# A change to a kernel

A Trainium2 kernel in raw Bass. Each change is traced through the code before it is run; then its result is given, and at the end why.

## The inputs

From the reference program:

~~~python
kernel_name = 'mk_seq_preln_d1_jaxref_r8_72a439'
_drawn_inputs = setup_inputs
def setup_inputs(seed: int=0):
    np.random.seed(seed)
    _w = jnp.asarray
    def _L0_attn_setup():
        import jax, jax.numpy as jnp
        import numpy as np
        B, N, D = (4, 512, 128)
        H, F = (16, 128)
        HD = D // H
        key = jax.random.key(seed)
        k1, k2, k3, k4, k5 = jax.random.split(key, 5)
        x = jax.random.normal(k1, (B, N, D), dtype=jnp.float32)
        W_qkv = jax.random.normal(k2, (3 * D, D), dtype=jnp.float32) * np.sqrt(2.0 / D)
        proj = jax.random.normal(k3, (H, HD, F), dtype=jnp.float32) / np.sqrt(HD)
        W_out = jax.random.normal(k4, (D, D), dtype=jnp.float32) * np.sqrt(2.0 / D)
        b_out = jnp.zeros((D,), dtype=jnp.float32)
        return {'x': x, 'W_qkv': W_qkv, 'proj': proj, 'W_out': W_out, 'b_out': b_out}
    _L0_attn_in = _L0_attn_setup()
    def _L0_ffn_setup():
        import jax, jax.numpy as jnp
        import numpy as np
        EMBED_DIM = 128
        HIDDEN_DIM = 512
        NUM_EXPERTS = 8
        TOP_K = 2
        key = jax.random.key(seed)
        ks = jax.random.split(key, 4)
        std1 = float(np.sqrt(2.0 / EMBED_DIM))
        std2 = float(np.sqrt(2.0 / HIDDEN_DIM))
        x = jax.random.normal(ks[0], (1, 256, EMBED_DIM), dtype=jnp.float32)
        w_router = jax.random.normal(ks[1], (EMBED_DIM, NUM_EXPERTS), dtype=jnp.float32) * 0.02
        w1 = jax.random.normal(ks[2], (NUM_EXPERTS, EMBED_DIM, HIDDEN_DIM), dtype=jnp.float32) * std1
        b1 = jnp.zeros((NUM_EXPERTS, HIDDEN_DIM), dtype=jnp.float32)
        w2 = jax.random.normal(ks[3], (NUM_EXPERTS, HIDDEN_DIM, EMBED_DIM), dtype=jnp.float32) * std2
        b2 = jnp.zeros((NUM_EXPERTS, EMBED_DIM), dtype=jnp.float32)
        return {'x': x, 'w_router': w_router, 'w1': w1, 'b1': b1, 'w2': w2, 'b2': b2}
    _L0_ffn_in = _L0_ffn_setup()
    _d = {'L0_attn_x': _L0_attn_in['x'], 'L0_attn_W_qkv': _L0_attn_in['W_qkv'], 'L0_attn_proj': _L0_attn_in['proj'], 'L0_attn_W_out': _L0_attn_in['W_out'], 'L0_attn_b_out': _L0_attn_in['b_out'], 'L0_ffn_w_router': _L0_ffn_in['w_router'], 'L0_ffn_w1': _L0_ffn_in['w1'], 'L0_ffn_b1': _L0_ffn_in['b1'], 'L0_ffn_w2': _L0_ffn_in['w2'], 'L0_ffn_b2': _L0_ffn_in['b2']}
    _x0 = _d['L0_attn_x']
    _d['L0_attn_x'] = jax.random.normal(jax.random.fold_in(jax.random.key(seed), 1), (8, 256, 128), dtype=_x0.dtype)
    del _x0
    return _d
def setup_inputs(seed=0):
    import zlib
    import numpy as np
    out = dict(_drawn_inputs(seed))
    spreads = {'L0_attn_b_out': (0.0, 0.1), 'L0_ffn_b1': (0.0, 0.377), 'L0_ffn_b2': (0.0, 0.378)}
    factors = {}
    for name, (base, spread) in spreads.items():
        noise = np.random.default_rng([zlib.crc32(name.encode()), seed]).standard_normal(out[name].shape)
        drawn = base * np.exp(spread * noise) if base else spread * noise
        out[name] = jnp.asarray(drawn.astype(out[name].dtype))
    for name, factor in factors.items():
        out[name] = (out[name] * factor).astype(out[name].dtype)
    return out
~~~

## The kernel

This version passes the check below. Parts that the changes do not touch are left out, as marked.

~~~python
import math
from contextlib import ExitStack
import concourse.bass as bass
from concourse import mybir
F32 = mybir.dt.float32
F32R = mybir.dt.float32r
U32 = mybir.dt.uint32
ALU = mybir.AluOpType
ACT = mybir.ActivationFunctionType
AX = mybir.AxisListType
P = 128
D = 128
B, N = 8, 256
T = B * N // P
TPB = N // P
H, HD, F = 16, 8, 128
G = 4
# ... lines 18 to 25 stand in the diff
E, HID = 8, 512
C = HID // P
GT = 512
TG = GT // P
NG = T * P // GT
EPS = 1e-5
# ... lines 32 to 34 left out
CONSTS = 6
def build(nc, x, wqkvT, proj3, woT, bout, wr, wcat, b1, b2, ident, expert_no, gates_dram, out):
    with ExitStack() as ctx:
        def sb(name, shape, dt=F32):
            return ctx.enter_context(nc.sbuf_tensor(name, shape, dt))
        def ps(name, shape):
            return ctx.enter_context(nc.psum_tensor(name, shape, F32))
        def sem(name):
            return ctx.enter_context(nc.semaphore(name))
        ident_s = sb("ident_s", [P, P])
# ... lines 45 to 49 left out
        w_raw = sb("w_raw", [P, 2, 2, HID])
        w_hi = sb("w_hi", [P, 2, E, HID], F32R)
        w_lo = sb("w_lo", [P, 2, E, HID], F32R)
        b1_s = sb("b1_s", [P, E, C])
        b2_s = sb("b2_s", [D, E])
        expert_no_s = sb("expert_no_s", [P, E])
        half_neg = sb("half_neg", [P, TC])
# ... lines 57 to 62 left out
        qk_hi = sb("qk_hi", [D, 2, T * P], F32R)
        qk_lo = sb("qk_lo", [D, 2, T * P], F32R)
        v_all = sb("v_all", [P, T, D])
        v_z = sb("v_z", [P, 2, TPB, H, 2 * SLOT])
        stack = sb("stack", [KS, 2, G, 2, N], F32R)
        exps = sb("exps", [P, RING, 512])
# ... lines 69 to 75 stand in the diff
        rden = sb("rden", [P, TPB * H])
        attn = sb("attn", [P, TPB, D])
        attnT = sb("attnT", [D, N])
        stats2 = sb("stats2", [P, TPB, 6])
        mv2 = sb("mv2", [P, TPB, 2])
        rstd2 = sb("rstd2", [P, TPB])
        x1_cur = sb("x1_cur", [P, 2, TPB, D])
        xn2 = sb("xn2", [P, TPB, D])
        xn2T = v_all[:].rearrange("p t d -> p (t d)")
        lmax = sb("lmax", [P, T])
        lexp = sb("lexp", [P, T, E])
        lsum = sb("lsum", [P, T])
        probs = sb("probs", [P, T, E])
        top8 = sb("top8", [P, T, 8])
        topi = sb("topi", [P, T, 8], U32)
# ... lines 91 to 98 stand in the diff
        gate_w = exps[:, 0:2, :]
        gel_hi = qk_hi[:, 0, :].rearrange("p (a n) -> p a n", n=GT)
        gel_lo = qk_lo[:, 0, :].rearrange("p (a n) -> p a n", n=GT)
# ... lines 102 to 111 stand in the diff
        projw_in = sem("projw_in")
        gate_in = [sem("gate_in_even"), sem("gate_in_odd")]
        w_in = [sem("w_in_even"), sem("w_in_odd")]
        x_in = [sem("x_in_0"), sem("x_in_1"), sem("x_in_rest")]
        pool_set = sem("pool_set")
# ... lines 117 to 125 left out
        xnT_sb = sem("xnT_sb")
        qk_mm = sem("qk_mm")
        v_mm = sem("v_mm")
        hi_done = sem("hi_done")
        lo_done = sem("lo_done")
        v_done = sem("v_done")
        feat_mm = sem("feat_mm")
        exp_done = sem("exp_done")
        feat_done = sem("feat_done")
        feat_used = sem("feat_used")
        vz_done = sem("vz_done")
        kvT_sb = sem("kvT_sb")
        kvz_ps = sem("kvz_ps")
        kvz_sb = sem("kvz_sb")
        atT_sb = sem("atT_sb")
# ... lines 141 to 145 left out
        attnT_sb = sem("attnT_sb")
        y_mm = sem("y_mm")
        x1_done = sem("x1_done")
        x1_kept = sem("x1_kept")
        l2_stats = sem("l2_stats")
        l2_mv = sem("l2_mv")
        l2_veps = sem("l2_veps")
        l2_rstd = sem("l2_rstd")
        l2_xn = sem("l2_xn")
        xn2T_ps = sem("xn2T_ps")
        xn2T_sb = sem("xn2T_sb")
# ... lines 157 to 159 left out
        whi_done = sem("whi_done")
        wlo_done = sem("wlo_done")
# ... lines 162 to 164 left out
        shifted = sem("shifted")
# ... lines 166 to 173 left out
        down_mm = sem("down_mm")
        gated_done = sem("gated_done")
        acc_done = sem("acc_done")
# ... lines 177 to 201 stand in the diff
            with eng.Fori(2, NG) as g:
                body(g, True, True)
            body(NG, False, True)
        x1_v = x_all[:].rearrange("p (b j) d -> p b (j d)", j=TPB)
        xn2T_v = xn2T.rearrange("p (b n) -> p b n", n=N)
        block = ctx.enter_context(nc.Block())
        @block.sync
        def _(sp):
# ... lines 210 to 218 left out
            hi_v = qk_hi[:].bitcast(F32).rearrange("p s (b n) -> p s b n", n=N)
            lo_v = qk_lo[:].bitcast(F32).rearrange("p s (b n) -> p s b n", n=N)
            st = stack[:].bitcast(F32)
            def stack_batch(b, k, hi_rows, lo_rows):
                for g in range(G):
                    there = stack_first[g] if is_first(b) else stack_in[k]
                    rows = slice(32 * g, 32 * g + 32)
                    for at, src in ((0, hi_rows), (32, lo_rows), (64, hi_rows)):
                        sp.dma_start(st[at:at + 32, k, g, :, :], src[rows]).then_inc(there, 16)
            sp.dma_start(woT_s[:], woT).then_inc(consts_in, 16)
            sp.dma_start(bout_s[:], bout).then_inc(consts_in, 16)
            sp.dma_start(wr_s[:], wr).then_inc(consts_in, 16)
            sp.dma_start(expert_no_s[:], expert_no).then_inc(consts_in, 16)
            sp.dma_start(b1_s[:], b1).then_inc(consts_in, 16)
            sp.dma_start(b2_s[:], b2).then_inc(consts_in, 16)
            sp.wait_ge(hi_done, 1)
# ... lines 235 to 255 stand in the diff
                sp.wait_ge(gateT_sb, g + 1)
                if g:
                    sp.wait_ge(gate_out, 16 * g)
                sp.dma_start(gates_v[:, g, :], gate_T[:, g % 2, :]).then_inc(gate_out, 16)
            def body(g, units, tail):
                if is_first(g):
                    gates_out(0)
                if units:
                    sp.wait_ge(gate_out, g * 16 + 16)
                    sp.sem_inc(sp_met)
                for e in range(E if units else 4):
                    if units:
                        if not (isinstance(g, int) and g == 0 and e < 2):
                            sp.wait_ge(gated_done, g * E + (e - 1))
                            sp.sem_inc(sp_met)
                        sp.dma_start(gate_w[:, e % 2, :], gates_v[e:e + 1, g, :].to_broadcast((P, GT))
                                     ).then_inc(gate_in[e % 2], 16)
                    if is_first(g) and e >= 5:
                        gates_out(e - 4)
# ... lines 275 to 281 stand in the diff
        def _(pool):
            pool.memset(half_neg[:], -0.5).then_inc(pool_set, 1)
            pool.memset(euler[:], math.e).then_inc(pool_set, 1)
            pool.wait_ge(pool_set, 2)
# ... lines 286 to 289 left out
            for c in range(CH):
# ... lines 291 to 294 left out
                pool.wait_ge(pool_set, 1)
                pool.tensor_tensor(rstd[:, ts], rstd[:, ts], half_neg[:], ALU.pow).then_inc(ln_rstd, 1)
            pool.wait_ge(ln_rstd, CH)
            pool.memset(stack[96:97, 1].bitcast(F32).rearrange("p g s n -> p (g s n)"), 1.0).then_inc(ones_set, 1)
            pool.wait_ge(ones_set, 3)
            pool.memset(v_z[:], 0.0).then_inc(pool_set, 1)
            pool.memset(kv_z[:], 0.0).then_inc(pool_set, 1)
            pool.wait_ge(pool_set, 3)
            ones_at = v_z[:].rearrange("p k j (s l h) c -> p l (k j s) h c", s=2, l=2)
# ... lines 304 to 351 stand in the diff
                for e in range(1, n_experts):
                    n = 7 * g + (e - 1)
                    if is_first(g) and e == 3:
                        t0 = logits_at[1][0]
                        last = lexp[:, t0:T, :].rearrange("p t e -> p (t e)")
                        pool.wait_ge(shifted, 2)
                        pool.tensor_tensor(last, euler[:], last, ALU.pow).then_inc(lexp_done, 1)
                        x_lo_of(3)
                    pool.wait_ge(gated_done, g * E + (e + 1))
# ... lines 361 to 368 left out
        def _(dve):
# ... lines 370 to 375 left out
            def norm_of(c):
                dve.wait_ge(ln_rstd, c + 1)
                if c >= 2:
                    dve.wait_ge(xnT_ps, c - 1)
                for j in range(TC):
                    t = c * TC + j
                    dve.tensor_scalar(xn[:, c % 2, j, :], x_all[:, t, :], mv[:, t, 0:1], rstd[:, t:t + 1],
                                      ALU.subtract, ALU.mult).then_inc(ln_xn, 1)
# ... lines 384 to 403 left out
            dve.tensor_tensor(proj_st[64:96, :], proj_raw[64:96, :], proj_st[64:96, :].bitcast(F32),
                              ALU.subtract).then_inc(proj_split, 1)
            lo_of(2)
            lo_of(3)
# ... lines 408 to 419 stand in the diff
                dve.wait_ge(atok_ps, b + 1)
                dve.tensor_scalar(rden[:], by_head[:, :, HD], 1e-8, None, ALU.add).then_inc(den_done, 1)
            def rden_of(b):
                dve.wait_ge(den_done, b + 1)
                dve.reciprocal(rden[:], rden[:]).then_inc(rden_done, 1)
            def attn_of(b):
                dve.wait_ge(rden_done, b + 1)
                dve.tensor_tensor(attn[:].rearrange("p j (h d) -> p (j h) d", d=HD), by_head[:, :, 0:HD],
                                  rden[:].rearrange("p (t o) -> p t o", o=1).to_broadcast((P, TPB * H, HD)),
                                  ALU.mult).then_inc(attn_done, 1)
            def x1_of(b, k):
# ... lines 431 to 460 stand in the diff
                nonlocal step
                step += 1
                ins.then_inc(route, 1)
# ... lines 464 to 466 left out
            def shifted_of(r):
                t0, t1, bank = logits_at[r]
# ... lines 469 to 505 left out
            def body(g, units, tail):
                for u in range(UE):
# ... lines 508 to 526 left out
                    if units and c % 2 == 1:
# ... lines 528 to 535 left out
                        dve.tensor_tensor(gel_lo[:, c, :], gel[:, c, :], gel_hi[:, c, :].bitcast(F32),
                                          ALU.subtract).then_inc(glo_done, 1)
                    if u % C == 3 and (units or u == 3) and not (u == 3 and not tail):
                        q = (u - 7) // C
                        ee, n = q % E, g * E + q
                        dve.wait_ge(down_mm, g * UE + (C * q + C))
                        dve.wait_ge(gate_in[ee % 2], g * (16 * E // 2) + 16 * (q // 2 + 1))
                        if ee == 0:
                            if tail:
                                dve.wait_ge(back_ps, g)
# ... lines 546 to 552 stand in the diff
                        dve.wait_ge(back_ps, g)
                        if isinstance(g, int) and g == 1:
# ... lines 555 to 561 stand in the diff
        def _(act):
            def xnT_of(c):
# ... lines 564 to 570 stand in the diff
                         feat_ps[:, 2 * (c % 2):2 * (c % 2) + 2, :]).then_inc(hi_done, 1)
            def v_of(c):
                act.wait_ge(v_mm, c + 1)
                act.copy(v_all[:, c * TC:(c + 1) * TC, :],
                         mix_ps[:].rearrange("p (t d) -> p t d", d=D)).then_inc(v_done, 1)
            xnT_of(0)
            act.wait_ge(projw_in, 16)
            act.copy(proj_st[0:KS - 1, :], proj_raw).then_inc(proj_split, 1)
# ... lines 579 to 581 left out
            for c in range(1, CH):
                if c + 1 < CH:
                    xnT_of(c + 1)
                hi_of(c)
                if c + 1 < CH:
# ... lines 587 to 629 stand in the diff
            x_hi_of(0)
            t1 = logits_at[0][1]
            act.wait_ge(shifted, 1)
            act.activation(lexp[:, 0:t1, :], lexp[:, 0:t1, :], ACT.Exp).then_inc(lexp_done, 1)
            act.wait_ge(pool_set, 1)
            act.activation(warm[:], half_neg[:, 0:1], ACT.Gelu_apprx_tanh)
            atT_of(B - 1)
            def body(g, units, tail):
                for u in range(UE if units else 0):
                    e, c = u // C, u % C
# ... lines 640 to 653 stand in the diff
                        act.wait_ge(gelu_done, g * UE + u)
                        if not (isinstance(g, int) and g == 0 and u < 5):
                            act.wait_ge(down_mm, g * UE + (u - 4))
                        act.copy(gel_hi[:, c - 1, :], gel[:, c - 1, :]).then_inc(ghi_act, 1)
                    if is_first(g) and u - 1 in GATES_AT:
                        q = GATES_AT[u - 1]
                        act.wait_ge(gateT_ps, q + 1)
                        if q >= 2:
                            act.wait_ge(gate_out, 16 * (q - 1))
                        act.copy(gate_T[:, q % 2, :], gate_bank(q)[0:E, :]).then_inc(gateT_sb, 1)
            groups(act, body)
        @block.tensor
        def _(pe):
# ... lines 667 to 670 left out
            def xnT_of(c):
# ... lines 672 to 674 left out
                for j in range(TC):
                    mm = pe.transpose(xnT_bank(c)[:, j * P:(j + 1) * P], xn[:, c % 2, j, :], ident_s[:])
                mm.then_inc(xnT_ps, 1)
            def qk_of(c):
# ... lines 679 to 681 left out
                for s in range(2):
                    mm = pe.matmul(feat_ps[:, 2 * (c % 2) + s, :], wqkvT_s[:, s * D:(s + 1) * D], xnT[:, c % 2, :],
                                   start=True, stop=True)
                mm.then_inc(qk_mm, 1)
            def v_of(c):
                if c:
                    pe.wait_ge(v_done, c)
                for j in range(TC):
                    mm = pe.matmul(mix_ps[:, j * D:(j + 1) * D], xnT[:, c % 2, j * P:(j + 1) * P],
# ... lines 691 to 696 left out
            for c in range(1, CH):
# ... lines 698 to 700 left out
                if c + 1 < CH:
                    v_of(c)
# ... lines 703 to 710 stand in the diff
                                   proj_st[:, g * 512:(g + 1) * 512], start=True, stop=True)
                else:
                    for h in (2 * (u - 8), 2 * (u - 8) + 1):
                        mm = pe.matmul(feat_ps[:, bank, (h % 2) * N:(h % 2 + 1) * N],
# ... lines 715 to 744 stand in the diff
                for j in range(TPB):
# ... lines 746 to 799 stand in the diff
                for t in range(t0, t1):
# ... lines 801 to 816 stand in the diff
                n = g * UE + u
                if u % 2:
# ... lines 819 to 822 left out
                if c == 0 and not (isinstance(g, int) and g == 0 and e < 2):
                    pe.wait_ge(gated_done, g * E + u // C - 1)
                if isinstance(n, int) and n == C:
# ... lines 826 to 837 stand in the diff
                if units:
                    pe.wait_ge(xhi_done, g + 1)
                    pe.wait_ge(xlo_done, g + 1)
                for u in range(UE if units else 8):
# ... lines 842 to 849 left out
                    if (units and u >= LAG) or (tail and u < LAG):
                        down(g, u - LAG)
# ... lines 852 to 865 stand in the diff
                        q = GATES_AT[u]
                        pe.wait_ge(gates_done, (1, 2, 2, 3)[q])
                        if q == 1:
                            pe.wait_ge(shifted, 2)
                        if q >= 2:
                            pe.wait_ge(gateT_sb, q)
                        for t in range(TG):
                            mm = pe.transpose(gate_bank(q)[0:E, t * P:(t + 1) * P], gate[:, 4 * q + t, :], ident_s[:])
                        mm.then_inc(gateT_ps, 1)
                    if tail and u == 7:
                        if units:
                            if not (isinstance(g, int) and g == 1):
# ... lines 878 to 884 stand in the diff
                            pe.wait_ge(gated_done, g * E)
                            mm = back_of(gated[:, 1, :], False, True)
                        mm.then_inc(back_ps, 1)
            groups(pe, body)
# ... lines 889 to 921 left out
~~~

## The check

Each version is built for the chip and then run in the instruction-level simulator with its race detector on. The run must end, and the outputs must be finite and agree with the reference within bounds. A version can fail by a data race, a semaphore race, a deadlock, NaN or inf, wrong values, a read of memory that it has not written, or a refusal by the build. The simulator fills memory that was never written with NaN and refuses most reads of bytes that still belong to an earlier tile.

## Change 1, to the kernel above

~~~diff
--- before.py
+++ after.py
@@ -18,8 +18,8 @@
 HG = H // G
 KS = 97
 U = 16
-RING = 4
-FR = 8
+RING = 6
+FR = 12
 SLOT = 16
 CH = 4
 TC = T // CH
@@ -69,7 +69,7 @@
         feats = sb("feats", [P, FR, 512])
         xn = feats[:, 0:2, :].rearrange("p k (j d) -> p k j d", d=D)
         proj_raw = feats[0:KS - 1, 4:8, :].rearrange("p a n -> p (a n)")
-        xnT = exps[:, 0:2, :]
+        xnT = exps[:, 4:6, :]
         kvT = sb("kvT", [P, 2 * F])
         kv_z = sb("kv_z", [F, H, 2 * SLOT])
         atT = sb("atT", [P, 2 * N])
@@ -91,8 +91,8 @@
         topf = sb("topf", [P, T, 2])
         chosen = sb("chosen", [P, 2, T, E])
         gate = sb("gate", [P, T, E])
-        gate_T = sb("gate_T", [E, 2, GT])
-        res = sb("res", [P, TG, D])
+        gate_T = exps[0:E, 3:5, :]
+        res = exps[:, 2, :].rearrange("p (t d) -> p t d", d=D)
         gel = feats[:, 0:4, :]
         acc = feats[:, 4, :]
         gated = feats[:, 6:8, :]
@@ -102,10 +102,11 @@
         x_hi = qk_hi[:, 1, :].rearrange("p (g n) -> p g n", n=GT)
         x_lo = qk_lo[:, 1, :].rearrange("p (g n) -> p g n", n=GT)
         feat_ps = ps("feat_ps", [P, RING, 512])
-        kv_ps = ps("kv_ps", [P, 512])
-        at_ps = ps("at_ps", [P, 512])
+        sum_ps = ps("sum_ps", [P, 512])
         mix_ps = ps("mix_ps", [P, 512])
-        x_ps = ps("x_ps", [P, 512])
+        aux_ps = feat_ps[:, 2, :]
+        x_ps = feat_ps[:, 1, :]
+        hid_at = (3, 4, 5, 0)
         consts_in = sem("consts_in")
         first_in = sem("first_in")
         ones_set = sem("ones_set")
@@ -177,25 +178,20 @@
         back_ps = sem("back_ps")
         res_done = sem("res_done")
         stored = sem("stored")
-        dve_met = sem("dve_met")
-        pool_met = sem("pool_met")
         sp_met = sem("sp_met")
         stack_in = [sem("stack_in_even"), sem("stack_in_odd")]
         stack_first = [sem(f"stack_first_{g}") for g in range(G)]
-        logits_at = ((0, T - TG, kv_ps), (T - TG, T, at_ps))
+        logits_at = ((0, T - TG, aux_ps), (T - TG, T, aux_ps))
+        def used_by(n):
+            u = n % U
+            return n // U * U + (u + 1 if u < 8 else 8 + (u - 8) // 2 * 2 + 2)
         def is_first(b):
             return isinstance(b, int) and b == 0
-        def batches(eng, body):
-            body(0, 0, 0, True, False, False)
-            body(1, 1, 0, True, True, False)
-            with eng.Fori(0, B // 2 - 1) as i:
-                body(i * 2 + 2, 0, i + 1, True, True, True)
-                body(i * 2 + 3, 1, i + 1, True, True, True)
         GATES_AT = {2: 0, 18: 1, 22: 2, 28: 3}
         def xnT_bank(c):
-            return x_ps if c % 2 == 0 else kv_ps
+            return feat_ps[:, 4 + c % 2, :]
         def gate_bank(q):
-            return kv_ps if q == 0 else at_ps
+            return sum_ps if q == 0 else aux_ps
         def groups(eng, body):
             body(0, True, False)
             body(1, True, True)
@@ -235,21 +231,14 @@
             sp.wait_ge(lo_done, 1)
             for b in range(2):
                 stack_batch(b, b, hi_v[:, :, b, :], lo_v[:, :, b, :])
-            wcat_v = wcat.rearrange("(i k) p w n -> i k p w n", k=2)
-            hi_k = qk_hi[:].bitcast(F32).rearrange("p s (i k n) -> p s i k n", n=N, k=2)
-            lo_k = qk_lo[:].bitcast(F32).rearrange("p s (i k n) -> p s i k n", n=N, k=2)
-            with sp.Fori(1, B // 2) as i:
-                for k in range(2):
-                    sp.wait_ge(feat_mm, i * (2 * U) + (k - 1) * U)
-                    sp.sem_inc(sp_met)
-                    sp.wait_ge(hi_done, i + 1)
-                    sp.sem_inc(sp_met)
-                    sp.wait_ge(lo_done, i + 1)
-                    sp.sem_inc(sp_met)
-                    stack_batch(i, k, hi_k[:, :, i, k, :], lo_k[:, :, i, k, :])
-                    sp.wait_ge(wlo_done, i * 2 + (k - 1))
-                    sp.sem_inc(sp_met)
-                    sp.dma_start(w_raw[:, k, :, :], wcat_v[i, k]).then_inc(w_in[k], 16)
+            for b in range(2, B):
+                k = b % 2
+                sp.wait_ge(feat_mm, (b - 1) * U)
+                sp.wait_ge(hi_done, b // 2 + 1)
+                sp.wait_ge(lo_done, b // 2 + 1)
+                stack_batch(b, k, hi_v[:, :, b, :], lo_v[:, :, b, :])
+                sp.wait_ge(wlo_done, b - 1)
+                sp.dma_start(w_raw[:, k, :, :], wcat[b]).then_inc(w_in[k], 16)
             ot = out.rearrange("(g t p) d -> g p t d", p=P, t=TG)
             gates_v = gates_dram.rearrange("e (g n) -> e g n", n=GT)
             def gates_out(g):
@@ -275,7 +264,7 @@
                     if tail and e == 3:
                         sp.wait_ge(res_done, g)
                         sp.sem_inc(sp_met)
-                        sp.dma_start(ot[g - 1], res[:]).then_inc(stored, 16)
+                        sp.dma_start(ot[g - 1], res).then_inc(stored, 16)
             groups(sp, body)
             sp.wait_ge(stored, 16 * NG)
         @block.gpsimd
@@ -304,48 +293,51 @@
             for l in range(2):
                 pool.memset(ones_at[:, l, :, :, SLOT * l + HD], 1.0).then_inc(pool_set, 1)
             v_src = v_all[:].rearrange("p (b j) (s l h d) -> p b l (j s) h d", j=TPB, s=2, l=2, h=HG)
-            def body(b, k, r, units, tail, norm):
-                if units:
-                    pool.wait_ge(v_done, r + 1)
-                    pool.sem_inc(pool_met)
-                    if not (isinstance(b, int) and b < 2):
-                        pool.wait_ge(feat_used, b * U - (2 * U - 8))
-                        pool.sem_inc(pool_met)
-                    for l in range(2):
-                        dst = v_z[:, k, :, :, :].rearrange("p j (s l h) c -> p l (j s) h c", s=2, l=2)
-                        pool.tensor_copy(dst[:, l, :, :, SLOT * l:SLOT * l + HD], v_src[:, b, l]).then_inc(vz_done, 1)
-                if norm:
-                    pool.wait_ge(x1_done, b - 1)
-                    pool.sem_inc(pool_met)
-                    pool.wait_ge(l2_mv, b * 2 - 2)
-                    pool.sem_inc(pool_met)
-                    pool.tensor_scalar(rstd2[:], mv2[:, :, 1], EPS, None, ALU.add).then_inc(l2_veps, 1)
-                    pool.wait_ge(l2_veps, b - 1)
-                    pool.tensor_tensor(rstd2[:], rstd2[:], half_neg[:, 0:TPB], ALU.pow).then_inc(l2_rstd, 1)
-                    pool.wait_ge(l2_rstd, b - 1)
-                    pool.sem_inc(pool_met)
-                    for j in range(TPB):
-                        pool.tensor_scalar(xn2[:, j, :], x1_cur[:, k, j, :], mv2[:, j, 0:1], rstd2[:, j:j + 1],
-                                           ALU.subtract, ALU.mult).then_inc(l2_xn, 1)
-                    pool.tensor_copy(x1_v[:, b - 2, :], x1_cur[:, k].rearrange("p j d -> p (j d)")).then_inc(x1_kept, 1)
-                if is_first(b):
+            def vz_of(b):
+                k = b % 2
+                pool.wait_ge(v_done, b // 2 + 1)
+                if b >= 2:
+                    pool.wait_ge(feat_used, (b - 2) * U + 8)
+                for l in range(2):
+                    dst = v_z[:, k, :, :, :].rearrange("p j (s l h) c -> p l (j s) h c", s=2, l=2)
+                    pool.tensor_copy(dst[:, l, :, :, SLOT * l:SLOT * l + HD], v_src[:, b, l]).then_inc(vz_done, 1)
+            def norm_of(b):
+                k = b % 2
+                pool.wait_ge(x1_done, b + 1)
+                pool.wait_ge(l2_mv, b * 2 + 2)
+                pool.tensor_scalar(rstd2[:], mv2[:, :, 1], EPS, None, ALU.add).then_inc(l2_veps, 1)
+                pool.wait_ge(l2_veps, b + 1)
+                pool.tensor_tensor(rstd2[:], rstd2[:], half_neg[:, 0:TPB], ALU.pow).then_inc(l2_rstd, 1)
+                pool.wait_ge(l2_rstd, b + 1)
+                for j in range(TPB):
+                    pool.tensor_scalar(xn2[:, j, :], x1_cur[:, k, j, :], mv2[:, j, 0:1], rstd2[:, j:j + 1],
+                                       ALU.subtract, ALU.mult).then_inc(l2_xn, 1)
+                pool.tensor_copy(x1_v[:, b, :], x1_cur[:, k].rearrange("p j d -> p (j d)")).then_inc(x1_kept, 1)
+            def split_of(e):
+                k = e % 2
+                pool.wait_ge(w_in[k], e // 2 * 16 + 16)
+                pool.tensor_copy(w_hi[:, :, e, :], w_raw[:, k, :, :]).then_inc(whi_done, 1)
+                pool.wait_ge(whi_done, e + 1)
+                pool.tensor_tensor(w_lo[:, :, e, :], w_raw[:, k, :, :], w_hi[:, :, e, :].bitcast(F32),
+                                   ALU.subtract).then_inc(wlo_done, 1)
+            for b in range(B):
+                vz_of(b)
+                if b >= 2:
+                    norm_of(b - 2)
+                if b == 0:
                     pool.wait_ge(consts_in, 16 * CONSTS)
                     pool.wait_ge(ln_xn, T)
                     pool.tensor_tensor(x_all[:], x_all[:],
                                        bout_s[:].rearrange("p (o d) -> p o d", o=1).to_broadcast((P, T, D)),
                                        ALU.add).then_inc(xb_done, 1)
-                if units:
-                    pool.wait_ge(whi_done, b * 2 + 2)
-                    pool.tensor_tensor(w_lo[:, :, b, :], w_raw[:, k, :, :], w_hi[:, :, b, :].bitcast(F32),
-                                       ALU.subtract).then_inc(wlo_done, 1)
-            batches(pool, body)
+                split_of(b)
             def x_lo_of(g):
                 pool.wait_ge(xhi_done, g + 1)
                 pool.tensor_tensor(x_lo[:, g, :], xn2T[:, g * GT:(g + 1) * GT], x_hi[:, g, :].bitcast(F32),
                                    ALU.subtract).then_inc(xlo_done, 1)
             x_lo_of(0)
-            body(B, 0, B // 2, False, True, True)
-            body(B + 1, 1, B // 2, False, False, True)
+            norm_of(B - 2)
+            norm_of(B - 1)
             x_lo_of(1)
             x_lo_of(2)
             def sum_experts(g, n_experts):
@@ -408,12 +400,10 @@
             by_head = mix_ps[:].rearrange("p (t c) -> p t c", c=SLOT)
             def l2_stats_of(b, k):
                 dve.wait_ge(x1_done, b + 1)
-                dve.sem_inc(dve_met)
                 for j in range(TPB):
                     dve.bn_stats(stats2[:, j, :], x1_cur[:, k, j, :]).then_inc(l2_stats, 1)
             def l2_mv_of(b):
                 dve.wait_ge(l2_stats, b * 2 + 2)
-                dve.sem_inc(dve_met)
                 for j in range(TPB):
                     dve.bn_aggr(mv2[:, j, :], stats2[:, j, :]).then_inc(l2_mv, 1)
             def den_of(b):
@@ -431,30 +421,29 @@
                 dve.wait_ge(y_mm, b + 1)
                 dve.tensor_tensor(x1_cur[:, k].rearrange("p j d -> p (j d)"), mix_ps[:, 0:TPB * D], x1_v[:, b, :],
                                   ALU.add).then_inc(x1_done, 1)
-            def body(b, k, r, units, tail, norm):
+            for b in range(B):
                 for u in range(U):
-                    dve.wait_ge(exp_done, b * U + (u + 1))
-                    if not (isinstance(b, int) and b * U + u < FR):
-                        dve.wait_ge(feat_used, b * U + (u + 1 - FR))
-                    dve.scalar_tensor_tensor(out=feats[:, u % FR, :], in0=exps[:, u % RING, :], scalar=1.0,
-                                             in1=feat_ps[:, u % RING, :], op0=ALU.min, op1=ALU.max
+                    n = b * U + u
+                    dve.wait_ge(exp_done, n + 1)
+                    if n >= FR:
+                        dve.wait_ge(feat_used, used_by(n - FR))
+                    dve.scalar_tensor_tensor(out=feats[:, n % FR, :], in0=exps[:, n % RING, :], scalar=1.0,
+                                             in1=feat_ps[:, n % RING, :], op0=ALU.min, op1=ALU.max
                                              ).then_inc(feat_done, 1)
-                    if norm and u == 0:
-                        l2_stats_of(b - 2, k)
-                    if norm and u == 1:
+                    if b >= 2 and u == 0:
                         l2_mv_of(b - 2)
-                    if tail and u == 6:
+                    if b >= 1 and u == 4:
                         den_of(b - 1)
-                    if tail and u == 7:
+                    if b >= 1 and u == 5:
                         rden_of(b - 1)
-                    if tail and u == 8:
+                    if b >= 1 and u == 6:
                         attn_of(b - 1)
-                    if tail and u == 15:
-                        if isinstance(b, int):
+                    if b >= 1 and u == 14:
+                        if b == 1:
                             dve.wait_ge(xb_done, 1)
-                        x1_of(b - 1, 1 - k)
-            batches(dve, body)
-            l2_stats_of(B - 2, 0)
+                        x1_of(b - 1, 1 - b % 2)
+                    if b >= 1 and u == 15:
+                        l2_stats_of(b - 1, 1 - b % 2)
             l2_mv_of(B - 2)
             step = 0
             def link(ins):
@@ -546,7 +535,7 @@
                         elif not (isinstance(g, int) and g == 0 and ee < 3):
                             dve.wait_ge(acc_done, g * 7 + {1: 0, 2: -1, 7: -2}.get(ee, ee - 2))
                         dve.scalar_tensor_tensor(out=acc if ee == 0 else gated[:, ee % 2, :],
-                                                 in0=(x_ps, mix_ps)[ee % 2][:], scalar=b2_s[:, ee:ee + 1],
+                                                 in0=(x_ps, mix_ps[:])[ee % 2], scalar=b2_s[:, ee:ee + 1],
                                                  in1=gate_w[:, ee % 2, :], op0=ALU.add, op1=ALU.mult
                                                  ).then_inc(gated_done, 1)
                     if tail and u == 9:
@@ -555,7 +544,7 @@
                             dve.wait_ge(x1_kept, B)
                         else:
                             dve.wait_ge(stored, g * 16 - 16)
-                        dve.tensor_tensor(res[:].rearrange("p t d -> p (t d)"), kv_ps[:], x1_g[:, g - 1, :],
+                        dve.tensor_tensor(res.rearrange("p t d -> p (t d)"), sum_ps[:], x1_g[:, g - 1, :],
                                           ALU.add).then_inc(res_done, 1)
             groups(dve, body)
         @block.scalar
@@ -564,7 +553,7 @@
                 act.wait_ge(xnT_ps, c + 1)
                 if c >= 2:
                     act.wait_ge(v_mm, c - 1)
-                act.copy(xnT[:, c % 2, :], xnT_bank(c)[:]).then_inc(xnT_sb, 1)
+                act.copy(xnT[:, c % 2, :], xnT_bank(c)).then_inc(xnT_sb, 1)
             def hi_of(c):
                 act.wait_ge(qk_mm, c + 1)
                 act.copy(qk_hi[:, :, c * TC * P:(c + 1) * TC * P],
@@ -587,43 +576,42 @@
                     v_of(c)
             def atT_of(b):
                 act.wait_ge(feat_used, b * U + U)
-                act.copy(atT[:], at_ps[:]).then_inc(atT_sb, 1)
-            def attnT_of(b):
+                act.copy(atT[:], sum_ps[:]).then_inc(atT_sb, 1)
+            def attnT_of(b, bank):
                 act.wait_ge(attnT_ps, b + 1)
-                act.copy(attnT[:], at_ps[:, 0:N]).then_inc(attnT_sb, 1)
-            def xn2T_of(b):
+                act.copy(attnT[:], bank[:, 0:N]).then_inc(attnT_sb, 1)
+            def xn2T_of(b, bank):
                 act.wait_ge(xn2T_ps, b + 1)
-                act.copy(xn2T_v[:, b, :], at_ps[:, N:2 * N]).then_inc(xn2T_sb, 1)
-            def body(b, k, r, units, tail, norm):
+                act.copy(xn2T_v[:, b, :], bank[:, N:2 * N]).then_inc(xn2T_sb, 1)
+            def kvT_of(b):
+                act.wait_ge(feat_used, b * U + 8)
+                act.copy(kvT[:], sum_ps[:, 0:2 * F]).then_inc(kvT_sb, 1)
+            def kvz_of(b):
+                act.wait_ge(kvz_ps, b + 1)
+                src = sum_ps[:, 2 * F:4 * F].rearrange("p (s h l c) -> p l s h c", s=2, h=HG, l=2)
+                dst = kv_z[:].rearrange("p (s l h) c -> p l s h c", s=2, l=2)
+                for l in range(2):
+                    cp = act.copy(dst[:, l, :, :, SLOT * l:SLOT * l + SLOT], src[:, l])
+                cp.then_inc(kvz_sb, 1)
+            act.wait_ge(pool_set, 4)
+            for b in range(B):
                 for u in range(U):
-                    if units:
-                        act.wait_ge(feat_mm, b * U + (u + 1))
-                        act.activation(exps[:, u % RING, :], feat_ps[:, u % RING, :], ACT.Exp,
-                                       bias=-1.0).then_inc(exp_done, 1)
-                    if is_first(b) and u == 1:
+                    n = b * U + u
+                    act.wait_ge(feat_mm, n + 1)
+                    act.activation(exps[:, n % RING, :], feat_ps[:, n % RING, :], ACT.Exp,
+                                   bias=-1.0).then_inc(exp_done, 1)
+                    if b == 0 and u == 1:
                         v_of(CH - 1)
-                    if tail and u == 5:
+                    if b >= 1 and u == 5:
                         atT_of(b - 1)
-                    if norm and u == 10:
-                        xn2T_of(b - 2)
-                    if units and u in (2, 3):
-                        w = u - 2
-                        act.wait_ge(w_in[k], r * 16 + 16)
-                        act.copy(w_hi[:, w, b, :], w_raw[:, k, w, :]).then_inc(whi_done, 1)
-                    if units and u == 11:
-                        act.wait_ge(feat_used, b * U + 8)
-                        act.copy(kvT[:], kv_ps[:, 0:2 * F]).then_inc(kvT_sb, 1)
-                    if tail and u == 12:
-                        attnT_of(b - 1)
-                    if units and u == 13:
-                        act.wait_ge(kvz_ps, b + 1)
-                        src = kv_ps[:, 2 * F:4 * F].rearrange("p (s h l c) -> p l s h c", s=2, h=HG, l=2)
-                        dst = kv_z[:].rearrange("p (s l h) c -> p l s h c", s=2, l=2)
-                        for l in range(2):
-                            cp = act.copy(dst[:, l, :, :, SLOT * l:SLOT * l + SLOT], src[:, l])
-                        cp.then_inc(kvz_sb, 1)
-            act.wait_ge(pool_set, 4)
-            batches(act, body)
+                    if u == 13:
+                        if b >= 1:
+                            attnT_of(b - 1, mix_ps)
+                        kvT_of(b)
+                        if b >= 2:
+                            xn2T_of(b - 2, sum_ps)
+                    if u == 15:
+                        kvz_of(b)
             def x_hi_of(g):
                 act.wait_ge(xn2T_sb, 2 * g + 2)
                 act.copy(x_hi[:, g, :], xn2T[:, g * GT:(g + 1) * GT]).then_inc(xhi_done, 1)
@@ -640,14 +628,14 @@
                     act.wait_ge(hid_mm, g * UE + (u + 1))
                     if not (isinstance(g, int) and g == 0 and u < 4):
                         act.wait_ge(glo_done, g * UE + (u - 3))
-                    act.activation(gel[:, c, :], feat_ps[:, c, :], ACT.Gelu_apprx_tanh,
+                    act.activation(gel[:, c, :], feat_ps[:, hid_at[c], :], ACT.Gelu_apprx_tanh,
                                    bias=b1_s[:, e, c:c + 1]).then_inc(gelu_done, 1)
                     if is_first(g) and u == 2:
-                        xn2T_of(B - 2)
+                        xn2T_of(B - 2, aux_ps)
                     if is_first(g) and u == 4:
-                        attnT_of(B - 1)
+                        attnT_of(B - 1, aux_ps)
                     if is_first(g) and u == 11:
-                        xn2T_of(B - 1)
+                        xn2T_of(B - 1, aux_ps)
                     if is_first(g) and u in (6, 8, 14):
                         x_hi_of({6: 1, 8: 2, 14: 3}[u])
                     if c % 2 == 1:
@@ -703,8 +691,11 @@
             pe.wait_ge(proj_split, 2)
             pe.wait_ge(ones_set, 3)
             pe.wait_ge(lo_done, CH - 1)
-            def feature(k, u):
-                bank = u % RING
+            def feature(b, u):
+                n, k = b * U + u, b % 2
+                bank = n % RING
+                if n >= RING:
+                    pe.wait_ge(feat_done, n - RING + 1)
                 if u < 8:
                     g, j = u // 2, u % 2
                     mm = pe.matmul(feat_ps[:, bank, :], stack[:, k, g, 1, j * P:(j + 1) * P],
@@ -715,30 +706,43 @@
                                        proj_st[:, h * F:(h + 1) * F], stack[:, k, h // HG, 0, :],
                                        start=True, stop=True)
                 mm.then_inc(feat_mm, 1)
-            def kv_round(k, u):
-                g, j = u // 2, u % 2
-                for h in range(HG):
-                    mm = pe.matmul(kv_ps[32 * h:32 * h + 32, (g // 2) * F:(g // 2 + 1) * F],
-                                   v_z[:, k, j, HG * g + h, :], feats[:, u, h * F:(h + 1) * F],
-                                   start=(g % 2 == 0 and j == 0), stop=(g % 2 == 1 and j == 1))
-                mm.then_inc(feat_used, 1)
-            def attn_round(g):
-                for h in range(HG):
-                    mm = pe.matmul(at_ps[32 * h:32 * h + 32, (g // 2) * N:(g // 2 + 1) * N],
-                                   kv_z[:, HG * g + h, :], feats[:, 2 * g + h // 2, (h % 2) * N:(h % 2 + 1) * N],
-                                   start=(g % 2 == 0), stop=(g % 2 == 1))
-                mm.then_inc(feat_used, 2)
+            def kv_rounds(b, us):
+                pe.wait_ge(feat_done, b * U + us[-1] + 1)
+                for u in us:
+                    g, j = u // 2, u % 2
+                    at = (b * U + u) % FR
+                    for h in range(HG):
+                        mm = pe.matmul(sum_ps[32 * h:32 * h + 32, (g // 2) * F:(g // 2 + 1) * F],
+                                       v_z[:, b % 2, j, HG * g + h, :], feats[:, at, h * F:(h + 1) * F],
+                                       start=(g % 2 == 0 and j == 0), stop=(g % 2 == 1 and j == 1))
+                    mm.then_inc(feat_used, 1)
+            def attn_rounds(b, gs):
+                pe.wait_ge(feat_done, b * U + 8 + 2 * gs[-1] + 2)
+                for g in gs:
+                    at = [(b * U + 8 + 2 * g + i) % FR for i in range(2)]
+                    for h in range(HG):
+                        mm = pe.matmul(sum_ps[32 * h:32 * h + 32, (g // 2) * N:(g // 2 + 1) * N],
+                                       kv_z[:, HG * g + h, :], feats[:, at[h // 2], (h % 2) * N:(h % 2 + 1) * N],
+                                       start=(g % 2 == 0), stop=(g % 2 == 1))
+                    mm.then_inc(feat_used, 2)
+            def kvz_of(b):
+                pe.wait_ge(kvT_sb, b + 1)
+                for s in range(2):
+                    mm = pe.transpose(sum_ps[:, (2 + s) * F:(3 + s) * F], kvT[:, s * F:(s + 1) * F], ident_s[:])
+                mm.then_inc(kvz_ps, 1)
             def atok_of(b):
                 pe.wait_ge(atT_sb, b + 1)
+                if b:
+                    pe.wait_ge(x1_done, b)
                 for j in range(TPB):
                     for s in range(2):
                         mm = pe.transpose(mix_ps[:, (2 * j + s) * P:(2 * j + s + 1) * P],
                                           atT[:, s * N + j * P:s * N + (j + 1) * P], ident_s[:])
                 mm.then_inc(atok_ps, 1)
-            def attnT_of(b):
+            def attnT_of(b, bank):
                 pe.wait_ge(attn_done, b + 1)
                 for j in range(TPB):
-                    mm = pe.transpose(at_ps[:, j * P:(j + 1) * P], attn[:, j, :], ident_s[:])
+                    mm = pe.transpose(bank[:, j * P:(j + 1) * P], attn[:, j, :], ident_s[:])
                 mm.then_inc(attnT_ps, 1)
             def y_of(b):
                 pe.wait_ge(attnT_sb, b + 1)
@@ -746,54 +750,51 @@
                     mm = pe.matmul(mix_ps[:, j * D:(j + 1) * D], attnT[:, j * P:(j + 1) * P], woT_s[:],
                                    start=True, stop=True)
                 mm.then_inc(y_mm, 1)
-            def xn2T_of(b):
+            def xn2T_of(b, bank):
                 pe.wait_ge(l2_xn, b * 2 + 2)
                 for j in range(TPB):
-                    mm = pe.transpose(at_ps[:, N + j * P:N + (j + 1) * P], xn2[:, j, :], ident_s[:])
+                    mm = pe.transpose(bank[:, N + j * P:N + (j + 1) * P], xn2[:, j, :], ident_s[:])
                 mm.then_inc(xn2T_ps, 1)
-            def body(b, k, r, units, tail, norm):
-                if not is_first(b):
+            for b in range(B):
+                if b:
+                    k, r = b % 2, b // 2
                     pe.wait_ge(stack_in[k], r * (12 * 16) + 12 * 16 * k)
-                for u in range(U):
-                    if is_first(b) and u == 2:
-                        pe.wait_ge(lo_done, CH)
-                    if is_first(b) and u < 8 and u % 2 == 0:
-                        pe.wait_ge(stack_first[u // 2], 3 * 16)
-                    if units:
-                        if not (isinstance(b, int) and b * U + u < RING):
-                            pe.wait_ge(feat_done, b * U + (u + 1 - RING))
-                        feature(k, u)
-                    if is_first(b) and u == 0:
+                for q in range(U // 2):
+                    for u in (2 * q, 2 * q + 1):
+                        if b == 0 and u == 2:
+                            pe.wait_ge(lo_done, CH)
+                        if b == 0 and u < 8 and u % 2 == 0:
+                            pe.wait_ge(stack_first[u // 2], 3 * 16)
+                        feature(b, u)
+                    if b == 0 and q == 0:
                         v_of(CH - 1)
-                    if tail and u in (2, 3, 4):
-                        attn_round(u - 1)
-                    if units and u == 4:
+                    if b and q == 0:
+                        pe.wait_ge(kvz_sb, b)
+                        attn_rounds(b - 1, (0, 1))
+                    if b and q == 2:
+                        attn_rounds(b - 1, (2, 3))
+                    if b and q == 3:
+                        if b == 1:
+                            pe.wait_ge(consts_in, 16 * CONSTS)
+                            pe.wait_ge(v_done, CH)
+                        atok_of(b - 1)
+                    if q == 4:
                         pe.wait_ge(vz_done, b * 2 + 2)
-                    if units and 4 <= u < 12:
-                        kv_round(k, u - 4)
-                    if tail and u == 7:
-                        if norm:
-                            pe.wait_ge(x1_done, b - 1)
-                        atok_of(b - 1)
-                    if norm and u == 9:
-                        xn2T_of(b - 2)
-                    if tail and u == 11:
-                        if norm:
+                        if b:
+                            pe.wait_ge(atT_sb, b)
+                        kv_rounds(b, (0, 1, 2, 3))
+                    if q == 6:
+                        if b >= 1:
+                            attnT_of(b - 1, mix_ps)
+                        if b >= 2:
+                            xn2T_of(b - 2, sum_ps)
+                        kv_rounds(b, (4, 5, 6, 7))
+                    if q == 7:
+                        if b >= 2:
                             pe.wait_ge(xn2T_sb, b - 1)
-                        attnT_of(b - 1)
-                    if units and u == 13:
-                        pe.wait_ge(kvT_sb, b + 1)
-                        for s in range(2):
-                            mm = pe.transpose(kv_ps[:, (2 + s) * F:(3 + s) * F], kvT[:, s * F:(s + 1) * F], ident_s[:])
-                        mm.then_inc(kvz_ps, 1)
-                    if tail and u == 14:
-                        if isinstance(b, int):
-                            pe.wait_ge(consts_in, 16 * CONSTS)
-                        y_of(b - 1)
-                    if units and u == 15:
-                        pe.wait_ge(kvz_sb, b + 1)
-                        attn_round(0)
-            batches(pe, body)
+                        kvz_of(b)
+                        if b >= 1:
+                            y_of(b - 1)
             def logits_of(r):
                 t0, t1, bank = logits_at[r]
                 pe.wait_ge(xn2T_sb, t1 // TPB)
@@ -801,16 +802,16 @@
                     mm = pe.matmul(bank[:, (t - t0) * E:(t - t0 + 1) * E], xn2T[:, t * P:(t + 1) * P], wr_s[:],
                                    start=True, stop=True)
                     mm.then_inc(logit_mm, 1)
+            pe.wait_ge(kvz_sb, B)
+            attn_rounds(B - 1, (0, 1))
             logits_of(0)
-            pe.wait_ge(feat_done, B * U)
-            for g in (1, 2, 3):
-                attn_round(g)
+            attn_rounds(B - 1, (2, 3))
             pe.wait_ge(wlo_done, E)
             def up(g, u):
                 e, c = u // C, u % C
                 lhs = slice(c * P, (c + 1) * P)
                 for i, (w, xs) in enumerate(((w_hi, x_hi), (w_hi, x_lo), (w_lo, x_hi))):
-                    mm = pe.matmul(feat_ps[:, c, :], w[:, 0, e, lhs], xs[:, g, :], start=(i == 0), stop=(i == 2))
+                    mm = pe.matmul(feat_ps[:, hid_at[c], :], w[:, 0, e, lhs], xs[:, g, :], start=(i == 0), stop=(i == 2))
                 mm.then_inc(hid_mm, 1)
             def down(g, u):
                 e, c = (u // C) % E, u % C
@@ -826,12 +827,12 @@
                     pe.wait_ge(x1_done, B)
                 lhs = slice(c * P, (c + 1) * P)
                 for i, (w, xs) in enumerate(((w_hi, gel_hi), (w_hi, gel_lo), (w_lo, gel_hi))):
-                    mm = pe.matmul((x_ps, mix_ps)[e % 2][:], w[:, 1, e, lhs], xs[:, c, :],
+                    mm = pe.matmul((x_ps, mix_ps[:])[e % 2], w[:, 1, e, lhs], xs[:, c, :],
                                    start=(c == 0 and i == 0), stop=(c == C - 1 and i == 2))
                 mm.then_inc(down_mm, 1)
             def back_of(part, start, stop):
                 for t in range(TG):
-                    mm = pe.matmul(kv_ps[:, t * P:(t + 1) * P], part[:, t * P:(t + 1) * P], ident_s[:],
+                    mm = pe.matmul(sum_ps[:, t * P:(t + 1) * P], part[:, t * P:(t + 1) * P], ident_s[:],
                                    start=(start and t == 0), stop=(stop and t == TG - 1))
                 return mm
             def body(g, units, tail):
@@ -852,14 +853,15 @@
                     if is_first(g) and u == 1:
                         atok_of(B - 1)
                     if is_first(g) and u == 2:
-                        xn2T_of(B - 2)
+                        pe.wait_ge(shifted, 1)
+                        xn2T_of(B - 2, aux_ps)
                     if is_first(g) and u == 3:
                         pe.wait_ge(xn2T_sb, B - 1)
-                        attnT_of(B - 1)
+                        attnT_of(B - 1, aux_ps)
                     if is_first(g) and u == 4:
                         y_of(B - 1)
                     if is_first(g) and u == 11:
-                        xn2T_of(B - 1)
+                        xn2T_of(B - 1, aux_ps)
                     if is_first(g) and u == 15:
                         logits_of(1)
                     if is_first(g) and u in GATES_AT:
@@ -878,7 +880,7 @@
                                 pe.wait_ge(res_done, g - 1)
                             pe.wait_ge(acc_done, g * 7)
                             for t in range(TG):
-                                mm = pe.transpose(kv_ps[:, t * P:(t + 1) * P], acc[:, t * P:(t + 1) * P], ident_s[:])
+                                mm = pe.transpose(sum_ps[:, t * P:(t + 1) * P], acc[:, t * P:(t + 1) * P], ident_s[:])
                         else:
                             pe.wait_ge(gated_done, g * E - 1)
                             back_of(gated[:, 0, :], False, False)
~~~

### Trace

1. Hunks, in order.
 - RING 4→6, FR 8→12: `exps`, `feats` and `feat_ps` grow.
 - `xnT` moves to `exps[:, 4:6]`; `gate_T` to `exps[0:E, 3:5]`; `res` to `exps[:, 2]`.
 - PSUM: `kv_ps`, `at_ps` and `x_ps` give way to `sum_ps`; `x_ps` is feat bank 1, `aux_ps` bank 2, and `hid_at` gives banks 3, 4, 5, 0.
 - `batches`, `dve_met` and `pool_met` go; `used_by` arrives; `xnT_bank` becomes feat banks 4 and 5.
 - SP: an unrolled loop over b = 2..7. Pool: `vz_of`, `norm_of`, and `split_of`, which takes over the `w_hi` copy from ACT.
 - DVE, ACT and PE: unrolled batches with new interleaving, with `sum_ps` shared by kv, kvz, attn and xn2T.
 - Expert phase: bank renames and one added `pe.wait_ge(shifted, 1)`.

2. Space. PSUM: 6 + 1 + 1 = 8 banks, exactly full. SBUF bytes per partition, with the hidden declarations inferred from their uses:
 - constants, weights and small: 3104 + 8192 + 65536 + 208 = 77040
 - x_all, statistics, euler, warm: about 8900; proj_st: 8192
 - qk 32768, v_all 8192, v_z 8192, stack 16384
 - exps 12288, feats 24576
 - kvT, kv_z, atT 5120; rden, attn, attnT 2176; stats2, mv2, rstd2 72; x1_cur and xn2 3072; routing 3840

 The sum is about 210,812. The Trainium skill's SBUF page gives about 208 KiB usable, 212,992. It fits with about 2 KiB spare. Dropping `gate_T` (4096) and `res` (2048) is what makes it fit. The hidden lines leave a small uncertainty.

3. Prologue aliasing. `qk_of` uses banks 0..3 and `xnT_bank` banks 4 and 5. Feature 0 follows `lo_done` 3 (c=2, banks 0 and 1 read); u=2 waits for `lo_done` CH (banks 2 and 3). Banks 4 and 5 were read by the ACT copies before `qk_of` could consume them. Does exp n=4 or 5 overwrite `xnT`? `v_of(3)` reads `exps[5]`, and PE issues it after features 0 and 1. ACT runs its own `v_of(CH - 1)`, waiting for `v_mm` 4, at u=1, before those exps. `exps[4]` was last read by `v_of(2)`, ahead of the features on PE, whose matmuls complete in order.

4. Rings. Feature n waits for `feat_done >= n-5`, so bank and exps slot n%6 have been read. DVE n waits for `used_by(n-12)`: n=12 needs 1, n=16 needs 5, n=20 needs used_by(8)=10, n=24 needs 14, n=28 needs 17. PE counts per batch: kv 8, then attn 2 per g (10, 12, 14, 16). Attn g reads u=8+2g and 8+2g+1, which agrees with the formula. Both consumers index slots by `(b * U + u) % FR`. For b=7, n=112 gives slot 4, and u=8 gives slot 0.

5. Can the schedule deadlock? Batch b≥1.
 - PE q=0 waits for `kvz_sb` b, which ACT gives at u=15 of b-1 after PE q=7. `kvT_of` at ACT u=13 needs only kv rounds from q=6.
 - DVE u=4 blocks on `atok_ps` b, issued at PE q=3. That needs features 6 and 7 (`feat_done` through u=1) and `atT_sb` from ACT u=5, after attn (2,3) at q=2.
 - ACT u=13 needs `attnT_ps`, issued at q=6; features 12 and 13 need DVE through u=7, and attn is done at u=6.
 - At q=6 `xn2T_of(b-2)` needs Pool `norm_of(b-2)`, which needs `l2_mv` from DVE u=0 of b and `x1_done` from u=14 of b-1.
 - DVE u=14 needs `y_mm`, at q=7, needing features 14 and 15 (`feat_done` through u=9) and ACT u=13 only.
 - Pool iteration b waits in `split_of(b)` for DMA gated by `feat_mm (b-1)*U` and `wlo_done b-1`, both earlier. No cycle appears.

6. Does `sum_ps` mix open groups or collide? Kv us 0..3 is the whole group for columns 0:128, closed at g=1, j=1; us 4..7 is the next one. `xn2T_of` into columns 256:512 sits between them. The Trainium skill's PSUM page says a first matmul clears bits over the bank and quadrants but leaves data, so closed groups keep their sums. Attn pairs (0,1) and (2,3) are each complete too. Readers: atT is closed by `pe.wait_ge(atT_sb, b)` before kv; kvT by `kvT_sb`; xn2T by `xn2T_sb` b-1 before kvz; kvz by `kvz_sb`. ACT's xn2T copy follows `feat_used` b*16+8, so PE is no longer writing the bank.

7. `mix_ps`: atok, then den/rden/attn, then `attnT_of` after `attn_done`, then `y_of` after `attnT_sb`, then x1. The next atok waits for `x1_done`. The first waits for `v_done` CH. Closed.

8. Statistics buffers. `l2_stats_of(b-1)` now runs at u=15 and overwrites `stats2`; were the earlier aggregates finished? `x1_done` b follows `y_mm`, after PE's xn2T(b-2), after `l2_xn`, after `l2_mv`. The same chain covers `mv2` and `xn2`. `x1_cur[0]` rewritten at b=3: y_mm 3 follows PE's wait for Pool's norm(1), which comes after norm(0)'s copy on Pool. Closed.

9. Weights. `split_of(e)` waits for `w_in[k]` at e//2*16+16, copies, waits for `whi_done` e+1, then subtracts. SP refills w_raw[k] for b after `wlo_done` b-1, covering expert b-2. Its copy finished before the subtract. Both Pool operands are in SBUF. `wcat[b]` is [P, 2, 512], matching `w_raw[:, k]`. Stack waits: b=2 needs 192, b=3 needs 384, with 12 DMAs of 16 each. Refill waits for `feat_mm (b-1)*U`, so no foreign increment can meet a wait.

10. Tail. `logits_of(0)` writes bank 2 after attn (0,1), which waits for `feat_done` 112+12=124. Bank 2's last feature is n=122, so it is free. It needs `xn2T_sb` 6, given at b=7, u=13. Up writes banks 3, 4, 5, 0 (n=123..126), and down uses bank 1 (n=127), after attn (2,3) waits for 128. Bank 2's next write, xn2T(6) at u=2, waits for `shifted` 1. DVE can reach that from logits(0), and ACT's exp precedes the groups. Then attnT waits for `xn2T_sb` 7, xn2T(7) follows through `l2_xn`, and logits(1) waits for `xn2T_sb` 8.

11. Gate 0 transposes into `sum_ps` at u=2, which ACT's `atT_of(7)` reads. `atok_of(B - 1)` at u=1 already waited for `atT_sb` 8. `gate_T` in exps 3 and 4: DVE's last reads are n=123 and 124. PE had `feat_done` 128 before `hid_mm`, which ACT awaited. `res` in slot 2 does not overlap gate_w (0,1) or gate_T (3,4).

12. Removed `sem_inc` calls on `dve_met` and `pool_met` sat beside waits that are now straight-line. Hidden lines could name a removed object, but none printed does.

13. Forecast: no printed line leaves a fault. The riskiest new access is `logits_of(0)` writing feat bank 2 while features are still being consumed; `pe.wait_ge(feat_done, b * U + 8 + 2 * gs[-1] + 2)` (124) closes it. The remaining doubt is the narrow SBUF margin and the hidden lines. The version should pass.

Verdict before the run: it passes the check (chance of passing: 84 in 100).

### Result

The version passed the check. It also gave the right result on a Trainium2 chip.

## Why change 1 passed

A near version failed with a data race:

~~~text
RaceCondition: Single-core race (core 0)
WRITE(exps) without proper synchronization with prior op READ(exps) which is PE instruction #42, but this WRITE is only synchronized with PE instructions through #41.
Prior Instruction I-2790 :  PE Matmult wait:S[v_done]>=3 out=[dt.float32@mix_ps_set:[[512, 128], [1, 128]]] in=[dt.float32@wqkvT_s_set+256:[[384, 128], [1, 128]], dt.float32@exps_set+512:[[3072, 128], [1, 128]]] start_tensor_calc=True stop_tensor_calc=True tile_size=(128, 128) tile_position=(0, 0) 
[cut]
~~~

From that version to this one:

~~~diff
--- before.py
+++ after.py
@@ -70,5 +70,5 @@
         xn = feats[:, 0:2, :].rearrange("p k (j d) -> p k j d", d=D)
         proj_raw = feats[0:KS - 1, 4:8, :].rearrange("p a n -> p (a n)")
-        xnT = exps[:, 0:2, :]
+        xnT = exps[:, 4:6, :]
         kvT = sb("kvT", [P, 2 * F])
         kv_z = sb("kv_z", [F, H, 2 * SLOT])
~~~

The place most easily broken is `xnT` inside `exps`. PE now issues features 0 and 1 together and only then `v_of(CH - 1)`, which reads `xnT[:, 1, :]`. With `xnT = exps[:, 0:2, :]` that is slot 1. ACT's exp for n=1 writes slot 1 after only `act.wait_ge(feat_mm, n + 1)`, that is 2. Feature 1 satisfies this before `v_of(3)` runs, and ACT's own `v_of(CH - 1)` comes after that exp.

The near version's message fits: the prior read is a matmul with `S[v_done]>=3` on `exps_set+512`, which is slot 1, and the write is synchronized only through PE #41, one short of #42. The cut message does not print the writer; likely it is exp n=1, with #41 the feature 1 matmul.

`xnT = exps[:, 4:6, :]` moves the read to slot 5, first rewritten by exp n=5. By then ACT has waited for `v_mm` 4 at u=1, and `feat_mm` 6 also follows `v_of(3)`; the Trainium skill states that matmuls complete in program order.

The kernel before the change could use slots 0 and 1: PE ran `v_of(CH - 1)` after feature 0, so `feat_mm` 2 followed it.

The deciding rule, that a write needs a wait covering another engine's earlier read, comes from code and message.

The trace in hindsight. Step 3 decided it: it placed `v_of(3)` "after features 0 and 1", put its read in `exps[5]`, and closed the exp write with ACT's wait for `v_mm` 4. Its account of PE order is what makes slot 1 fail in the near version.

The recounted values hold: `used_by` 1, 5, 10, 14, 17; waits 124 and 128; last ring uses 122 to 127; the byte sum 210,812.

Step 2 rests on hidden declarations, and step 12 on unseen lines; the pass settles that the build accepted both. Step 13 names `logits_of(0)` as the riskiest access. It is soundly closed, but the near version's run shows the fault was one line away at `xnT`.

To carry over. When a change reorders PE work so that a last read of an aliased buffer follows more of the producers whose semaphore frees its slot, recheck which wait the slot's first overwriter makes and whether that increment comes after the read.
